# A change to a kernel

A Trainium2 kernel in Tile for eight cores. Each change is traced through the code before it is run; then its result is given, and at the end why.

## The inputs

From the reference program:

~~~python
kernel_name = 'mk_xattn_ffn_d1_seqx_r4_a789c2'
~~~

The reference program's inputs, by name, type and shape, before any split over the cores:

~~~text
x: bfloat16 [4, 512, 256]
ctx_1024: bfloat16 [4, 512, 256]
L0_xattn_Wq: bfloat16 [256, 256]
L0_xattn_bq: bfloat16 [256]
L0_xattn_Wo: bfloat16 [256, 256]
L0_xattn_bo: bfloat16 [256]
L0_ffn_gate_w: bfloat16 [8, 256]
L0_ffn_gate_b: bfloat16 [8]
L0_ffn_w1: bfloat16 [8, 256, 352]
L0_ffn_b1: bfloat16 [8, 352]
L0_ffn_w3: bfloat16 [8, 256, 352]
L0_ffn_b3: bfloat16 [8, 352]
L0_ffn_w2: bfloat16 [8, 352, 256]
L0_ffn_b2: bfloat16 [8, 256]
L0_ffn_sw1: bfloat16 [256, 352]
L0_ffn_sb1: bfloat16 [352]
L0_ffn_sw3: bfloat16 [256, 352]
L0_ffn_sb3: bfloat16 [352]
L0_ffn_sw2: bfloat16 [352, 256]
L0_ffn_sb2: bfloat16 [256]
~~~

## The kernel

This version passes the check below.

~~~python
from concourse import mybir
import concourse.bass as bass
from concourse.masks import make_identity
BF = mybir.dt.bfloat16
F32 = mybir.dt.float32
U32 = mybir.dt.uint32
I32 = mybir.dt.int32
AF = mybir.ActivationFunctionType
OP = mybir.AluOpType
AX = mybir.AxisListType
ENG = mybir.EngineType
EPS = 1e-5
NCH = 25
GROUPS = [list(range(8))]
QLIM, KSCALE = 160.0, 0.4375
def input_shard_spec():
    return {
        "x": (("core_a", "core_b"), "hbm", None),
        "ctx_1024": (("core_a", "core_b"), None, None),
    }
def nosync(tc, a, b, why):
    tc.add_manual_dep(
        a.ins, b.ins.name,
        mybir.DependencyInfo(mybir.DependencyClass.NoSync, mybir.DependencyReason.DATA),
        reason=why,
    )
def kernel(tc, ins, outs):
    nc = tc.nc
    x, ctx = ins["x"], ins["ctx_1024"]
    Wq, bq, Wo, bo = (ins["L0_xattn_" + n] for n in ("Wq", "bq", "Wo", "bo"))
    P = {n: ins["L0_ffn_" + n] for n in ("gate_w", "gate_b", "w1", "b1", "w3", "b3", "w2", "b2", "sw1", "sb1", "sw3", "sb3", "sw2", "sb2")}
    out = outs[0]
    with (
        tc.sbuf_pool(name="cst", bufs=1) as cst,
        tc.sbuf_pool(name="wrk", bufs=2) as wrk,
        tc.psum_pool(name="ps", bufs=1) as ps,
    ):
        def T(shape, dt, name, pool=cst, **k):
            return pool.tile(shape, dt, name=name, **k)
        def SC(dt=F32):
            return ps.tile([128, 1024 if dt == F32 else 2048], dt, name="sc", tag="sc", bufs=2)
        def FB(dt=F32):
            return ps.tile([128, 512 if dt == F32 else 1024], dt, name="fb", tag="fb", bufs=2)
        def MB(dt=F32):
            return ps.tile([128, 512 if dt == F32 else 1024], dt, name="mb", tag="mb", bufs=1)
        def OB(dt=F32):
            return ps.tile([128, 512 if dt == F32 else 1024], dt, name="ob", tag="ob", bufs=1)
        xs = T([128, 2, 256], BF, "xs")
        cx = T([128, 4, 256], BF, "cx")
        wq = T([128, 2, 256], BF, "wq")
        wo = T([128, 2, 256], BF, "wo")
        rq = T([2, 128], BF, "rq")
        rows = T([64, 128], BF, "rows")
        bob = T([128, 256], BF, "bob")
        gbb = T([128, 8], BF, "gbb")
        gw = T([8, 256], BF, "gw")
        b2a = T([128, 256], BF, "b2a")
        nc.scalar.dma_start(out=xs[:], in_=x[0].rearrange("(j p) d -> p j d", p=128))
        nc.sync.dma_start(out=cx[:], in_=ctx[0].rearrange("(j p) d -> p j d", p=128))
        nc.sync.dma_start(out=wq[:], in_=Wq[:, :].rearrange("(k p) d -> p k d", p=128))
        nc.sync.dma_start(out=rq[:], in_=bq[:].rearrange("(k p) -> k p", p=128))
        nc.scalar.preload_act_table_set("natural_log_exp_and_others")
        ident = T([128, 128], BF, "ident")
        make_identity(nc, ident[:])
        epst = T([128, 1], F32, "epst")
        nc.vector.memset(epst[:], EPS)
        mask = T([128, 8, 128], BF, "mask")
        nc.vector.memset(mask[:], 1.0)
        for hs in (0, 4):
            m = mask[:, hs:hs + 4, :]
            nc.gpsimd.affine_select(out=m, in_=m, compare_op=OP.is_ge, fill=0.0, base=-16 * hs,
                                    pattern=[[-16, 4], [0, 128]], channel_multiplier=1)
            nc.gpsimd.affine_select(out=m, in_=m, compare_op=OP.is_ge, fill=0.0, base=16 * hs + 15,
                                    pattern=[[16, 4], [0, 128]], channel_multiplier=-1)
        vaug = T([128, 4, 16, 17], BF, "vaug")
        nc.vector.memset(vaug[:, :, :, 16:17], 1.0)
        nc.vector.memset(rows[:], 0.0)
        nc.vector.memset(b2a[:], 0.0)
        ones = T([128, 1], BF, "ones")
        nc.vector.memset(ones[:], 1.0)
        iota8 = T([128, 8], F32, "iota8")
        nc.gpsimd.iota(iota8[:], pattern=[[1, 8]], base=0, channel_multiplier=0, allow_small_or_imprecise_dtypes=True)
        w1 = T([128, 2, 3168], BF, "w1")
        w3 = T([128, 2, 3168], BF, "w3")
        w2 = T([128, NCH, 256], BF, "w2")
        nc.sync.dma_start(out=wo[:], in_=Wo[:, :].rearrange("(k p) d -> p k d", p=128))
        nc.sync.dma_start(out=bob[:], in_=bo[:].partition_broadcast(128))
        nc.sync.dma_start(out=gw[:], in_=P["gate_w"][:, :])
        for w, src in ((w1, "sw1"), (w3, "sw3")):
            nc.sync.dma_start(out=w[:, :, 2816:3168], in_=P[src][:, :].rearrange("(k p) h -> p k h", p=128))
        nc.sync.dma_start(out=rows[2:24, :], in_=P["b1"][:, :].flatten().rearrange("(c p) -> c p", p=128))
        nc.sync.dma_start(out=rows[24:26, :], in_=P["sb1"][0:256].rearrange("(c p) -> c p", p=128))
        nc.sync.dma_start(out=rows[26:27, 0:96], in_=P["sb1"][256:352].rearrange("(c p) -> c p", p=96))
        nc.sync.dma_start(out=rows[27:49, :], in_=P["b3"][:, :].flatten().rearrange("(c p) -> c p", p=128))
        nc.sync.dma_start(out=rows[49:51, :], in_=P["sb3"][0:256].rearrange("(c p) -> c p", p=128))
        nc.sync.dma_start(out=rows[51:52, 0:96], in_=P["sb3"][256:352].rearrange("(c p) -> c p", p=96))
        nc.sync.dma_start(out=gbb[:], in_=P["gate_b"][:].partition_broadcast(128))
        for e0 in (0, 2, 4, 6):
            for w, src in ((w1, "w1"), (w3, "w3")):
                for k in range(2):
                    nc.sync.dma_start(
                        out=w[:, k, e0 * 352:(e0 + 2) * 352].rearrange("p (e h) -> p e h", e=2),
                        in_=P[src][e0:e0 + 2, k * 128:(k + 1) * 128, :].rearrange("e p h -> p e h"),
                    )
        nc.sync.dma_start(out=w2[:, 22:24, :], in_=P["sw2"][0:256, :].rearrange("(c p) d -> p c d", p=128))
        nc.sync.dma_start(out=w2[0:96, 24, :], in_=P["sw2"][256:352, :])
        nc.sync.dma_start(out=b2a[0:8, :], in_=P["b2"][:, :])
        nc.sync.dma_start(out=b2a[8:9, :], in_=P["sb2"][:].unsqueeze(0))
        w2f = P["w2"][:, :, :].rearrange("e h d -> (e h) d")
        for a, b in ((0, 11), (11, 22)):
            nc.sync.dma_start(out=w2[:, a:b, :], in_=w2f[a * 128:b * 128, :].rearrange("(c p) d -> p c d", p=128))
        st = T([128, 2, 6], F32, "st")
        mv = T([128, 2, 2], F32, "mv")
        rstd = T([128, 2], F32, "rstd")
        xn = T([128, 2, 256], BF, "xn")
        xnT = T([128, 2, 2, 128], BF, "xnT")
        QT = T([128, 2, 2, 128], BF, "QT")
        KT = T([128, 2, 512], BF, "KT")
        bqb = T([128, 2], BF, "bqb")
        bq32 = T([128, 2], F32, "bq32")
        Qb = [[T([128, 8, 128], BF, f"Qb{j}{c}") for c in range(2)] for j in range(2)]
        ctT = T([128, 2, 512], BF, "ctT")
        def xnorm(j):
            nc.vector.bn_stats(st[:, j, :], xs[:, j, :])
            nc.vector.bn_aggr(mv[:, j, :], st[:, j, :])
            nc.scalar.activation(rstd[:, j:j + 1], mv[:, j, 1:2], AF.Ln, bias=epst[:])
            nc.scalar.activation(rstd[:, j:j + 1], rstd[:, j:j + 1], AF.Exp, scale=-0.5)
            nc.vector.tensor_scalar(xn[:, j, :], xs[:, j, :], mv[:, j, 0:1], rstd[:, j:j + 1], OP.subtract, OP.mult)
        def xtrans(j):
            p = FB(BF)
            for k in range(2):
                nc.tensor.transpose(p[:, k * 128:(k + 1) * 128], xn[:, j, k * 128:(k + 1) * 128], ident[:])
            nc.vector.tensor_copy(xnT[:, j, :, :].rearrange("p k t -> p (k t)"), p[:, 0:256])
        def qproj(j, c, mul):
            q = FB()
            for k in range(2):
                nc.tensor.matmul(q[:, 0:128], wq[:, k, c * 128:(c + 1) * 128], xnT[:, j, k, :], start=k == 0, stop=k == 1)
            nc.vector.tensor_scalar(QT[:, j, c, :], q[:, 0:128], bq32[:, c:c + 1], None, OP.add)
            for hs in (0, 4):
                mul.tensor_tensor(Qb[j][c][:, hs:hs + 4, :], QT[:, j, c, :].unsqueeze(1).to_broadcast([128, 4, 128]),
                                  mask[:, hs:hs + 4, :], OP.mult)
        def kproj(c, kps):
            for k in range(2):
                nc.tensor.matmul(kps[:, c * 512:(c + 1) * 512], wq[:, k, c * 128:(c + 1) * 128], ctT[:, k, :], start=k == 0, stop=k == 1)
            nc.scalar.copy(KT[:, c, :], kps[:, c * 512:(c + 1) * 512])
        xnorm(0)
        ctp = [OB(BF), MB(BF)]
        for k in range(2):
            for t in range(4):
                nc.tensor.transpose(ctp[k][:, t * 128:(t + 1) * 128], cx[:, t, k * 128:(k + 1) * 128], ident[:])
        xtrans(0)
        nc.scalar.copy(ctT[:, 0, :], ctp[0][:, 0:512])
        nc.vector.tensor_copy(ctT[:, 1, :], ctp[1][:, 0:512])
        bp = OB(BF)
        nc.tensor.transpose(bp[:, 0:2], rq[:], ident[0:2, 0:2])
        nc.vector.tensor_copy(bq32[:], bp[:, 0:2])
        nc.vector.tensor_copy(bqb[:], bp[:, 0:2])
        kps = SC()
        kproj(0, kps)
        qproj(0, 0, nc.vector)
        kproj(1, kps)
        vps = SC()
        for t in range(4):
            for k in range(2):
                nc.tensor.matmul(vps[:, t * 256:(t + 1) * 256], ctT[:, k, t * 128:(t + 1) * 128], wq[:, k, :], start=k == 0, stop=k == 1)
        for t in range(4):
            nc.vector.tensor_copy(vaug[:, t, :, 0:16], vps[:, t * 256:(t + 1) * 256].rearrange("p (h d) -> p h d", d=16))
        qproj(0, 1, nc.vector)
        xnorm(1)
        xtrans(1)
        for c in range(2):
            qproj(1, c, nc.gpsimd)
        sqK = T([128, 2, 512], BF, "sqK")
        sqQ = T([128, 2, 2, 128], BF, "sqQ")
        indK = T([128, 8], BF, "indK")
        nc.gpsimd.tensor_tensor(sqK[:], KT[:], KT[:], OP.mult)
        nc.gpsimd.tensor_tensor(sqQ[:], QT[:], QT[:], OP.mult)
        nc.vector.tensor_scalar(indK[:], mask[:, :, 0], KSCALE, None, OP.mult)
        gp = MB()
        for c in range(2):
            for t in range(4):
                i = c * 4 + t
                nc.tensor.matmul(gp[:, i * 8:(i + 1) * 8], sqK[:, c, t * 128:(t + 1) * 128], indK[:], start=True, stop=True)
            for j in range(2):
                i = 8 + c * 2 + j
                nc.tensor.matmul(gp[:, i * 8:(i + 1) * 8], sqQ[:, j, c, :], mask[:, :, 0], start=True, stop=True)
        gm = T([128, 1], F32, "gm")
        gf = T([128, 1], BF, "gf")
        gi = T([1, 1], I32, "gi")
        nc.vector.tensor_reduce(gm[:], gp[:, 0:96], AX.X, OP.max)
        nc.vector.tensor_scalar(gf[:], gm[:], QLIM, None, OP.is_gt)
        gp = MB()
        nc.tensor.matmul(gp[0:1, 0:1], gf[:], ones[:], start=True, stop=True)
        nc.vector.tensor_copy(gi[:], gp[0:1, 0:1])
        unsafe = nc.values_load(gi[0:1, 0:1], engines=[ENG.PE, ENG.DVE, ENG.Activation], min_val=0, max_val=128)
        cbp = MB()
        for c in range(2):
            nc.tensor.matmul(cbp[:, 0:256], bqb[:, c:c + 1].to_broadcast([128, 128]), wo[:, c, :], start=c == 0, stop=c == 1)
        cB = T([128, 256], F32, "cB")
        nc.vector.tensor_tensor(cB[:], cbp[:, 0:256], bob[:], OP.add)
        xr = T([128, 2, 256], F32, "xr")
        for j in range(2):
            nc.gpsimd.tensor_tensor(xr[:, j, :], xs[:, j, :], cB[:], OP.add)
        U = [T([128, NCH, 128], BF, f"U{j}") for j in range(2)]
        H = [T([128, NCH, 128], BF, f"H{j}") for j in range(2)]
        rwp = [T([128, 128], BF, f"rwp{j}") for j in range(2)]
        for j in range(2):
            nc.gpsimd.memset(U[j][:, 24, :], 0.0)
            nc.gpsimd.memset(rwp[j][:], 0.0)
            nc.gpsimd.memset(rwp[j][:, 8:9], 1.0)
        x2 = [T([128, 256], F32, f"x2{j}") for j in range(2)]
        x2T = [T([128, 2, 128], BF, f"x2T{j}") for j in range(2)]
        rw = [T([128, 8], F32, f"rw{j}") for j in range(2)]
        rwT = [T([128, 128], BF, f"rwT{j}") for j in range(2)]
        biasT = T([128, 64], F32, "biasT")
        gwT = T([128, 2, 8], BF, "gwT")
        def small_transposes():
            rps = MB(BF)
            for k in range(2):
                nc.tensor.transpose(rps[:, 64 + 8 * k:72 + 8 * k], gw[:, k * 128:(k + 1) * 128], ident[0:8, 0:8])
            nc.vector.tensor_copy(gwT[:], rps[:, 64:80].rearrange("p (k e) -> p k e", k=2))
            rps = MB(BF)
            nc.tensor.transpose(rps[:, 0:64], rows[:], ident[0:64, 0:64])
            nc.vector.tensor_copy(biasT[:], rps[:, 0:64])
        def normalise(at, o):
            ov = o[:, 0:272].rearrange("p (h d) -> p h d", d=17)
            rs = T([128, 16], F32, "rs", wrk)
            nc.vector.reciprocal(rs[:], ov[:, :, 16])
            nc.vector.tensor_tensor(at[:].rearrange("p (h d) -> p h d", d=16), ov[:, :, 0:16],
                                    rs[:].unsqueeze(2).to_broadcast([128, 16, 16]), OP.mult)
        def attention(j):
            o = OB()
            ov = o[:, 0:272].rearrange("p (h d) -> p h d", d=17)
            for s in range(4):
                c, hs = s // 2, (s % 2) * 4
                pt = T([128, 4, 512], BF, "pt", wrk)
                for p2 in range(2):
                    sc = SC()
                    for i in range(2):
                        t = 2 * p2 + i
                        nc.tensor.matmul(sc[:, i * 512:(i + 1) * 512], KT[:, c, t * 128:(t + 1) * 128],
                                         Qb[j][c][:, hs:hs + 4, :].rearrange("p h q -> p (h q)"), start=True, stop=True)
                    nc.scalar.activation(pt[:, 2 * p2:2 * p2 + 2, :], sc[:].rearrange("p (t n) -> p t n", t=2), AF.Exp, scale=0.25)
                for h in range(4):
                    for t in range(4):
                        nc.tensor.matmul(ov[:, 4 * s + h, :], pt[:, t, h * 128:(h + 1) * 128], vaug[:, t, 4 * s + h, :],
                                         start=t == 0, stop=t == 3)
            at = T([128, 256], BF, "at", wrk)
            normalise(at, o)
            with tc.If(unsafe > 0, preferred_fallthrough_block=False):
                o = OB()
                ov = o[:, 0:272].rearrange("p (h d) -> p h d", d=17)
                for h in range(16):
                    s = MB()
                    nc.tensor.matmul(s[:], Qb[j][h // 8][:, h % 8, :], KT[:, h // 8, :], start=True, stop=True)
                    mx = T([128, 1], F32, "mx", wrk)
                    pn = T([128, 512], BF, "pn", wrk)
                    pT = T([128, 4, 128], BF, "pT", wrk)
                    nc.vector.tensor_reduce(mx[:], s[:], AX.X, OP.max)
                    nc.vector.tensor_scalar(mx[:], mx[:], -0.25, None, OP.mult)
                    nc.scalar.activation(pn[:], s[:], AF.Exp, bias=mx[:], scale=0.25)
                    tp = MB(BF)
                    for t in range(4):
                        nc.tensor.transpose(tp[:, t * 128:(t + 1) * 128], pn[:, t * 128:(t + 1) * 128], ident[:])
                    nc.vector.tensor_copy(pT[:].rearrange("p t q -> p (t q)"), tp[:, 0:512])
                    for t in range(4):
                        nc.tensor.matmul(ov[:, h, :], pT[:, t, :], vaug[:, t, h, :], start=t == 0, stop=t == 3)
                normalise(at, o)
            return at
        def mid(j, at):
            tp = MB(BF)
            aT = T([128, 2, 128], BF, "aT", wrk)
            for k in range(2):
                nc.tensor.transpose(tp[:, k * 128:(k + 1) * 128], at[:, k * 128:(k + 1) * 128], ident[:])
            nc.vector.tensor_copy(aT[:].rearrange("p k t -> p (k t)"), tp[:, 0:256])
            op = MB()
            for k in range(2):
                nc.tensor.matmul(op[:, 0:256], aT[:, k, :], wo[:, k, :], start=k == 0, stop=k == 1)
            nc.vector.tensor_tensor(x2[j][:], op[:, 0:256], xr[:, j, :], OP.add)
            s2 = T([128, 6], F32, "s2", wrk)
            m2 = T([128, 2], F32, "m2", wrk)
            r2 = T([128, 1], F32, "r2", wrk)
            nc.vector.bn_stats(s2[:], x2[j][:])
            nc.vector.bn_aggr(m2[:], s2[:])
            nc.scalar.activation(r2[:], m2[:, 1:2], AF.Ln, bias=epst[:])
            nc.scalar.activation(r2[:], r2[:], AF.Exp, scale=-0.5)
            x2n = T([128, 256], BF, "x2n", wrk)
            nc.vector.tensor_scalar(x2n[:], x2[j][:], m2[:, 0:1], r2[:], OP.subtract, OP.mult)
            tp = MB(BF)
            for k in range(2):
                nc.tensor.transpose(tp[:, k * 128:(k + 1) * 128], x2n[:, k * 128:(k + 1) * 128], ident[:])
            nc.vector.tensor_copy(x2T[j][:].rearrange("p k t -> p (k t)"), tp[:, 0:256])
            xf = T([128, 256], F32, "xf", wrk)
            xl = T([128, 256], BF, "xl", wrk)
            xlT = T([128, 2, 128], BF, "xlT", wrk)
            nc.gpsimd.tensor_scalar(xf[:], x2[j][:], m2[:, 0:1], r2[:], OP.subtract, OP.mult)
            nc.gpsimd.tensor_tensor(xl[:], xf[:], x2n[:], OP.subtract)
            tp = MB(BF)
            for k in range(2):
                nc.tensor.transpose(tp[:, k * 128:(k + 1) * 128], xl[:, k * 128:(k + 1) * 128], ident[:])
            nc.vector.tensor_copy(xlT[:].rearrange("p k t -> p (k t)"), tp[:, 0:256])
            lg = MB()
            for n, (v, k) in enumerate([(v, k) for v in (x2T[j], xlT) for k in range(2)]):
                nc.tensor.matmul(lg[:, 0:8], v[:, k, :], gwT[:, k, :], start=n == 0, stop=n == 3)
            nm = T([128, 1], F32, "nm", wrk)
            ex = T([128, 8], F32, "ex", wrk)
            se = T([128, 1], F32, "se", wrk)
            sm = T([128, 8], F32, "sm", wrk)
            bi = T([128, 8], F32, "bi", wrk)
            t8 = T([128, 8], F32, "t8", wrk)
            i8 = T([128, 8], U32, "i8", wrk)
            f2 = T([128, 2], F32, "f2", wrk)
            r0 = T([128, 8], F32, "r0", wrk)
            nc.vector.tensor_reduce(nm[:], lg[:, 0:8], AX.X, OP.max, negate=True)
            e = nc.scalar.activation(ex[:], lg[:, 0:8], AF.Exp, bias=nm[:], accum_out=se[:])
            nc.vector.reciprocal(se[:], se[:])
            nc.vector.tensor_scalar(sm[:], ex[:], se[:], None, OP.mult)
            nc.vector.tensor_tensor(bi[:], sm[:], gbb[:], OP.add)
            nc.vector.max(t8[:], bi[:])
            nc.vector.max_index(i8[:], t8[:], bi[:])
            nc.vector.tensor_copy(f2[:], i8[:, 0:2])
            nc.vector.scalar_tensor_tensor(r0[:], iota8[:], f2[:, 0:1], sm[:], OP.is_equal, OP.mult)
            nc.vector.scalar_tensor_tensor(rw[j][:], iota8[:], f2[:, 1:2], sm[:], OP.is_equal, OP.mult)
            nc.vector.tensor_tensor(rw[j][:], rw[j][:], r0[:], OP.add)
            nc.vector.tensor_copy(rwp[j][:, 0:8], rw[j][:])
            tp = MB(BF)
            nc.tensor.transpose(tp[:, 0:128], rwp[j][:], ident[:])
            nc.vector.tensor_copy(rwT[j][:], tp[:, 0:128])
            return e
        def layer1(j, units, on_act):
            n = 0
            for kind, cs in units:
                f = SC() if kind == "sc" else FB()
                w = len(cs)
                for i, c in enumerate(cs):
                    m = 96 if c == 24 else 128
                    for g, wt in enumerate((w3, w1)):
                        for k in range(2):
                            nc.tensor.matmul(f[0:m, (g * w + i) * 128:(g * w + i + 1) * 128], wt[:, k, c * 128:c * 128 + m],
                                             x2T[j][:, k, :], start=k == 0, stop=k == 1)
                for i, c in enumerate(cs):
                    m = 96 if c == 24 else 128
                    tb = T([128, 128], BF, "tb", wrk, bufs=8)
                    b3c, b1c = biasT[0:m, 27 + c:28 + c], biasT[0:m, 2 + c:3 + c]
                    fb = f[0:m, i * 128:(i + 1) * 128]
                    if on_act(n):
                        nc.scalar.activation(tb[0:m, :], fb, AF.Identity, bias=b3c)
                    else:
                        nc.vector.tensor_scalar(tb[0:m, :], fb, b3c, None, OP.add)
                    nc.vector.scalar_tensor_tensor(U[j][0:m, c, :], f[0:m, (w + i) * 128:(w + i + 1) * 128], b1c, tb[0:m, :], OP.add, OP.mult)
                    n += 1
        def silu(j, c0, c1, after):
            a = nc.scalar.activation(H[j][:, c0:c1, :], U[j][:, c0:c1, :], AF.Silu)
            nosync(tc, a, after, "silu table after the exps")
        cuts = {352 * e // 128: (352 * e % 128, i) for i, e in enumerate((1, 2, 3, 5, 6, 7))}
        w2lo = T([128, 6, 256], BF, "w2lo")
        w2hi = T([128, 6, 256], BF, "w2hi")
        def split_w2():
            for c, (r, i) in cuts.items():
                nc.gpsimd.affine_select(out=w2lo[:, i, :], in_=w2[:, c, :], compare_op=OP.is_ge, fill=0.0,
                                        base=r - 1, pattern=[[0, 256]], channel_multiplier=-1)
                nc.gpsimd.affine_select(out=w2hi[:, i, :], in_=w2[:, c, :], compare_op=OP.is_ge, fill=0.0,
                                        base=-r, pattern=[[0, 256]], channel_multiplier=1)
        def layer2(j):
            z = MB()
            for c in (22, 23, 24):
                m = 96 if c == 24 else 128
                nc.tensor.matmul(z[:, 0:256], H[j][0:m, c, :], w2[0:m, c, :], start=c == 22, stop=False)
            nc.tensor.matmul(z[:, 0:256], rwT[j][:], b2a[:], start=False, stop=True)
            acc = T([128, 256], F32, "acc", wrk)
            nc.vector.tensor_tensor(acc[:], z[:, 0:256], x2[j][:], OP.add)
            fin = T([128, 256], BF, f"fin{j}")
            for e2 in range(4):
                oe = OB() if e2 % 2 == 0 else MB()
                for e in (2 * e2, 2 * e2 + 1):
                    lo, hi = 352 * e, 352 * (e + 1)
                    parts = []
                    for c in range(lo // 128, (hi + 127) // 128):
                        w = w2[:, c, :]
                        if c in cuts:
                            w = (w2hi if c * 128 < lo else w2lo)[:, cuts[c][1], :]
                        parts.append((c, w))
                    oo = oe[:, (e % 2) * 256:(e % 2) * 256 + 256]
                    for n, (c, w) in enumerate(parts):
                        nc.tensor.matmul(oo, H[j][:, c, :], w, start=n == 0, stop=n == len(parts) - 1)
                    nc.vector.scalar_tensor_tensor(fin[:] if e == 7 else acc[:], oo, rw[j][:, e:e + 1], acc[:], OP.mult, OP.add)
            return fin
        every = [T([128, 8, 256], BF, f"every{j}") for j in range(2)]
        def send(j, fin):
            with tc.collective(replica_groups=GROUPS, shared_outs=[every[j][:]], sems=1) as cc:
                (recv,) = cc.sems
                cc.remote_dma_broadcast_einops(every[j][:], fin[:], remote_sem=recv, repeat="R p f -> S p R f")
                cc.wait_inc(recv, 16, acquire=[every[j][:]])
            nc.sync.dma_start(out=out[:].flatten_outer_dims().rearrange("(r j p) d -> p j r d", j=2, p=128)[:, j], in_=every[j][:])
        UA = [("fb", (22, 23)), ("fb", (24,))] + [("fb", (c, c + 1)) for c in range(0, 22, 2)]
        UB = [("sc", (22, 23, 24)), ("fb", (0, 1)), ("sc", (2, 3, 4, 5)), ("fb", (6, 7)), ("sc", (8, 9, 10, 11)),
              ("fb", (12, 13)), ("sc", (14, 15, 16, 17)), ("fb", (18, 19)), ("fb", (20, 21))]
        SILU = ((22, 25), (0, 6), (6, 12), (12, 17), (17, 22))
        at0 = attention(0)
        small_transposes()
        with tc.high_priority():
            mid(0, at0)
        at1 = attention(1)
        layer1(0, UA, lambda n: n >= 14)
        split_w2()
        with tc.high_priority():
            last = mid(1, at1)
        for c0, c1 in SILU:
            silu(0, c0, c1, last)
        f0 = layer2(0)
        send(0, f0)
        layer1(1, UB, lambda n: True)
        for c0, c1 in SILU:
            silu(1, c0, c1, last)
        f1 = layer2(1)
        send(1, f1)
~~~

## The check

Each version is built for the chip and then run in the instruction-level simulator with its race detector on. The run must end, and the outputs must be finite and agree with the reference within bounds. A version can fail by a data race, a semaphore race, a deadlock, NaN or inf, wrong values, a read of memory that it has not written, or a refusal by the build. The simulator fills memory that was never written with NaN and refuses most reads of bytes that still belong to an earlier tile. Tile gives a tile its slot at its first write; tiles of one tag take their slots in the order in which the code first writes them, while other ready work may be reordered; a deadlock over slots is found when the kernel is built.

## Change 1, to the kernel above

~~~diff
--- before.py
+++ after.py
@@ -11,6 +11,7 @@
 ENG = mybir.EngineType
 EPS = 1e-5
 NCH = 25
+WARM = 7
 GROUPS = [list(range(8))]
 QLIM, KSCALE = 160.0, 0.4375
 def input_shard_spec():
@@ -109,150 +110,148 @@
         w2f = P["w2"][:, :, :].rearrange("e h d -> (e h) d")
         for a, b in ((0, 11), (11, 22)):
             nc.sync.dma_start(out=w2[:, a:b, :], in_=w2f[a * 128:b * 128, :].rearrange("(c p) d -> p c d", p=128))
+        zero = T([128, 512], BF, "zero")
+        nc.vector.memset(zero[:], 0.0)
         st = T([128, 2, 6], F32, "st")
         mv = T([128, 2, 2], F32, "mv")
         rstd = T([128, 2], F32, "rstd")
         xn = T([128, 2, 256], BF, "xn")
-        xnT = T([128, 2, 2, 128], BF, "xnT")
-        QT = T([128, 2, 2, 128], BF, "QT")
-        KT = T([128, 2, 512], BF, "KT")
+        xnT = [T([128, 2, 128], BF, f"xnT{j}") for j in range(2)]
+        QT = [[T([128, 128], BF, f"QT{j}{c}") for c in range(2)] for j in range(2)]
+        KT = [T([128, 512], BF, f"KT{c}") for c in range(2)]
         bqb = T([128, 2], BF, "bqb")
         bq32 = T([128, 2], F32, "bq32")
-        Qb = [[T([128, 8, 128], BF, f"Qb{j}{c}") for c in range(2)] for j in range(2)]
-        ctT = T([128, 2, 512], BF, "ctT")
-        def xnorm(j):
-            nc.vector.bn_stats(st[:, j, :], xs[:, j, :])
-            nc.vector.bn_aggr(mv[:, j, :], st[:, j, :])
-            nc.scalar.activation(rstd[:, j:j + 1], mv[:, j, 1:2], AF.Ln, bias=epst[:])
-            nc.scalar.activation(rstd[:, j:j + 1], rstd[:, j:j + 1], AF.Exp, scale=-0.5)
-            nc.vector.tensor_scalar(xn[:, j, :], xs[:, j, :], mv[:, j, 0:1], rstd[:, j:j + 1], OP.subtract, OP.mult)
-        def xtrans(j):
-            p = FB(BF)
-            for k in range(2):
-                nc.tensor.transpose(p[:, k * 128:(k + 1) * 128], xn[:, j, k * 128:(k + 1) * 128], ident[:])
-            nc.vector.tensor_copy(xnT[:, j, :, :].rearrange("p k t -> p (k t)"), p[:, 0:256])
-        def qproj(j, c, mul):
-            q = FB()
-            for k in range(2):
-                nc.tensor.matmul(q[:, 0:128], wq[:, k, c * 128:(c + 1) * 128], xnT[:, j, k, :], start=k == 0, stop=k == 1)
-            nc.vector.tensor_scalar(QT[:, j, c, :], q[:, 0:128], bq32[:, c:c + 1], None, OP.add)
-            for hs in (0, 4):
-                mul.tensor_tensor(Qb[j][c][:, hs:hs + 4, :], QT[:, j, c, :].unsqueeze(1).to_broadcast([128, 4, 128]),
-                                  mask[:, hs:hs + 4, :], OP.mult)
-        def kproj(c, kps):
-            for k in range(2):
-                nc.tensor.matmul(kps[:, c * 512:(c + 1) * 512], wq[:, k, c * 128:(c + 1) * 128], ctT[:, k, :], start=k == 0, stop=k == 1)
-            nc.scalar.copy(KT[:, c, :], kps[:, c * 512:(c + 1) * 512])
-        xnorm(0)
-        ctp = [OB(BF), MB(BF)]
-        for k in range(2):
-            for t in range(4):
-                nc.tensor.transpose(ctp[k][:, t * 128:(t + 1) * 128], cx[:, t, k * 128:(k + 1) * 128], ident[:])
-        xtrans(0)
-        nc.scalar.copy(ctT[:, 0, :], ctp[0][:, 0:512])
-        nc.vector.tensor_copy(ctT[:, 1, :], ctp[1][:, 0:512])
-        bp = OB(BF)
-        nc.tensor.transpose(bp[:, 0:2], rq[:], ident[0:2, 0:2])
-        nc.vector.tensor_copy(bq32[:], bp[:, 0:2])
-        nc.vector.tensor_copy(bqb[:], bp[:, 0:2])
-        kps = SC()
-        kproj(0, kps)
-        qproj(0, 0, nc.vector)
-        kproj(1, kps)
-        vps = SC()
-        for t in range(4):
-            for k in range(2):
-                nc.tensor.matmul(vps[:, t * 256:(t + 1) * 256], ctT[:, k, t * 128:(t + 1) * 128], wq[:, k, :], start=k == 0, stop=k == 1)
-        for t in range(4):
-            nc.vector.tensor_copy(vaug[:, t, :, 0:16], vps[:, t * 256:(t + 1) * 256].rearrange("p (h d) -> p h d", d=16))
-        qproj(0, 1, nc.vector)
-        xnorm(1)
-        xtrans(1)
-        for c in range(2):
-            qproj(1, c, nc.gpsimd)
-        sqK = T([128, 2, 512], BF, "sqK")
-        sqQ = T([128, 2, 2, 128], BF, "sqQ")
+        Qb = [[[T([128, 4, 128], BF, f"Qb{j}{c}{h}") for h in range(2)] for c in range(2)] for j in range(2)]
+        ctT = [T([128, 512], BF, f"ctT{k}") for k in range(2)]
+        sqK = [T([128, 512], BF, f"sqK{c}") for c in range(2)]
+        sqQ = [[T([128, 128], BF, f"sqQ{j}{c}") for c in range(2)] for j in range(2)]
         indK = T([128, 8], BF, "indK")
-        nc.gpsimd.tensor_tensor(sqK[:], KT[:], KT[:], OP.mult)
-        nc.gpsimd.tensor_tensor(sqQ[:], QT[:], QT[:], OP.mult)
-        nc.vector.tensor_scalar(indK[:], mask[:, :, 0], KSCALE, None, OP.mult)
-        gp = MB()
-        for c in range(2):
-            for t in range(4):
-                i = c * 4 + t
-                nc.tensor.matmul(gp[:, i * 8:(i + 1) * 8], sqK[:, c, t * 128:(t + 1) * 128], indK[:], start=True, stop=True)
-            for j in range(2):
-                i = 8 + c * 2 + j
-                nc.tensor.matmul(gp[:, i * 8:(i + 1) * 8], sqQ[:, j, c, :], mask[:, :, 0], start=True, stop=True)
         gm = T([128, 1], F32, "gm")
         gf = T([128, 1], BF, "gf")
         gi = T([1, 1], I32, "gi")
-        nc.vector.tensor_reduce(gm[:], gp[:, 0:96], AX.X, OP.max)
-        nc.vector.tensor_scalar(gf[:], gm[:], QLIM, None, OP.is_gt)
-        gp = MB()
-        nc.tensor.matmul(gp[0:1, 0:1], gf[:], ones[:], start=True, stop=True)
-        nc.vector.tensor_copy(gi[:], gp[0:1, 0:1])
-        unsafe = nc.values_load(gi[0:1, 0:1], engines=[ENG.PE, ENG.DVE, ENG.Activation], min_val=0, max_val=128)
-        cbp = MB()
-        for c in range(2):
-            nc.tensor.matmul(cbp[:, 0:256], bqb[:, c:c + 1].to_broadcast([128, 128]), wo[:, c, :], start=c == 0, stop=c == 1)
         cB = T([128, 256], F32, "cB")
-        nc.vector.tensor_tensor(cB[:], cbp[:, 0:256], bob[:], OP.add)
         xr = T([128, 2, 256], F32, "xr")
-        for j in range(2):
-            nc.gpsimd.tensor_tensor(xr[:, j, :], xs[:, j, :], cB[:], OP.add)
         U = [T([128, NCH, 128], BF, f"U{j}") for j in range(2)]
         H = [T([128, NCH, 128], BF, f"H{j}") for j in range(2)]
         rwp = [T([128, 128], BF, f"rwp{j}") for j in range(2)]
-        for j in range(2):
-            nc.gpsimd.memset(U[j][:, 24, :], 0.0)
-            nc.gpsimd.memset(rwp[j][:], 0.0)
-            nc.gpsimd.memset(rwp[j][:, 8:9], 1.0)
         x2 = [T([128, 256], F32, f"x2{j}") for j in range(2)]
         x2T = [T([128, 2, 128], BF, f"x2T{j}") for j in range(2)]
         rw = [T([128, 8], F32, f"rw{j}") for j in range(2)]
         rwT = [T([128, 128], BF, f"rwT{j}") for j in range(2)]
         biasT = T([128, 64], F32, "biasT")
         gwT = T([128, 2, 8], BF, "gwT")
-        def small_transposes():
+        for j in range(2):
+            nc.gpsimd.memset(U[j][:, 24, :], 0.0)
+            nc.gpsimd.memset(rwp[j][:], 0.0)
+            nc.gpsimd.memset(rwp[j][:, 8:9], 1.0)
+        def xstats(j):
+            nc.vector.bn_stats(st[:, j, :], xs[:, j, :])
+            nc.vector.bn_aggr(mv[:, j, :], st[:, j, :])
+            nc.scalar.activation(rstd[:, j:j + 1], mv[:, j, 1:2], AF.Ln, bias=epst[:])
+            nc.scalar.activation(rstd[:, j:j + 1], rstd[:, j:j + 1], AF.Exp, scale=-0.5)
+        def xnorm(j):
+            nc.vector.tensor_scalar(xn[:, j, :], xs[:, j, :], mv[:, j, 0:1], rstd[:, j:j + 1], OP.subtract, OP.mult)
+        def xtrans(j):
+            p = MB(BF)
+            for k in range(2):
+                nc.tensor.transpose(p[:, k * 128:(k + 1) * 128], xn[:, j, k * 128:(k + 1) * 128], ident[:])
+            nc.vector.tensor_copy(xnT[j][:].rearrange("p k t -> p (k t)"), p[:, 0:256])
+        def qproj(j, c, pool):
+            q = pool()
+            for k in range(2):
+                nc.tensor.matmul(q[:, 0:128], wq[:, k, c * 128:(c + 1) * 128], xnT[j][:, k, :], start=k == 0, stop=k == 1)
+            nc.vector.tensor_scalar(QT[j][c][:], q[:, 0:128], bq32[:, c:c + 1], None, OP.add)
+        def qmask(j, c, h, eng):
+            eng.tensor_tensor(Qb[j][c][h][:], QT[j][c][:].unsqueeze(1).to_broadcast([128, 4, 128]),
+                              mask[:, 4 * h:4 * h + 4, :], OP.mult)
+        def kproj(c):
+            kp = FB()
+            for k in range(2):
+                nc.tensor.matmul(kp[:], wq[:, k, c * 128:(c + 1) * 128], ctT[k][:], start=k == 0, stop=k == 1)
+            return kp
+        def vproj(t2):
+            vp = FB()
+            for t in (2 * t2, 2 * t2 + 1):
+                for k in range(2):
+                    nc.tensor.matmul(vp[:, (t % 2) * 256:(t % 2) * 256 + 256], ctT[k][:, t * 128:(t + 1) * 128], wq[:, k, :], start=k == 0, stop=k == 1)
+            nc.vector.tensor_copy(vaug[:, 2 * t2:2 * t2 + 2, :, 0:16], vp[:].rearrange("p (t h d) -> p t h d", t=2, d=16))
+        def gwt():
             rps = MB(BF)
             for k in range(2):
-                nc.tensor.transpose(rps[:, 64 + 8 * k:72 + 8 * k], gw[:, k * 128:(k + 1) * 128], ident[0:8, 0:8])
-            nc.vector.tensor_copy(gwT[:], rps[:, 64:80].rearrange("p (k e) -> p k e", k=2))
+                nc.tensor.transpose(rps[:, 8 * k:8 + 8 * k], gw[:, k * 128:(k + 1) * 128], ident[0:8, 0:8])
+            nc.vector.tensor_copy(gwT[:], rps[:, 0:16].rearrange("p (k e) -> p k e", k=2))
+        def biast():
             rps = MB(BF)
             nc.tensor.transpose(rps[:, 0:64], rows[:], ident[0:64, 0:64])
             nc.vector.tensor_copy(biasT[:], rps[:, 0:64])
+        def residual():
+            cbp = MB()
+            for c in range(2):
+                nc.tensor.matmul(cbp[:, 0:256], bqb[:, c:c + 1].to_broadcast([128, 128]), wo[:, c, :], start=c == 0, stop=c == 1)
+            nc.vector.tensor_tensor(cB[:], cbp[:, 0:256], bob[:], OP.add)
+            for j in range(2):
+                nc.gpsimd.tensor_tensor(xr[:, j, :], xs[:, j, :], cB[:], OP.add)
+        def guard_squares():
+            for c in range(2):
+                nc.gpsimd.tensor_tensor(sqK[c][:], KT[c][:], KT[c][:], OP.mult)
+                for j in range(2):
+                    nc.gpsimd.tensor_tensor(sqQ[j][c][:], QT[j][c][:], QT[j][c][:], OP.mult)
+        def guard_flag():
+            gp = MB()
+            for c in range(2):
+                for t in range(4):
+                    i = c * 4 + t
+                    nc.tensor.matmul(gp[:, i * 8:(i + 1) * 8], sqK[c][:, t * 128:(t + 1) * 128], indK[:], start=True, stop=True)
+                for j in range(2):
+                    i = 8 + c * 2 + j
+                    nc.tensor.matmul(gp[:, i * 8:(i + 1) * 8], sqQ[j][c][:], mask[:, :, 0], start=True, stop=True)
+            nc.vector.tensor_reduce(gm[:], gp[:, 0:96], AX.X, OP.max)
+            nc.vector.tensor_scalar(gf[:], gm[:], QLIM, None, OP.is_gt)
+        def guard_sum():
+            gp = MB()
+            nc.tensor.matmul(gp[0:1, 0:1], gf[:], ones[:], start=True, stop=True)
+            nc.vector.tensor_copy(gi[:], gp[0:1, 0:1])
+        att = {}
+        def S(k):
+            j, s, p2 = k // 8, (k % 8) // 2, k % 2
+            c, h = s // 2, s % 2
+            sc = SC()
+            for i in range(2):
+                t = 2 * p2 + i
+                nc.tensor.matmul(sc[:, i * 512:(i + 1) * 512], KT[c][:, t * 128:(t + 1) * 128],
+                                 Qb[j][c][h][:].rearrange("p h q -> p (h q)"), start=True, stop=True)
+            att[k] = sc
+        def E(k):
+            j, s, p2 = k // 8, (k % 8) // 2, k % 2
+            if p2 == 0:
+                att["pt", j, s] = T([128, 4, 512], BF, "pt", wrk)
+            pt = att["pt", j, s]
+            nc.scalar.activation(pt[:, 2 * p2:2 * p2 + 2, :], att.pop(k)[:].rearrange("p (t n) -> p t n", t=2), AF.Exp, scale=0.25)
+        def PV(k):
+            j, s = k // 8, (k % 8) // 2
+            if s == 0:
+                att["o", j] = OB()
+            ov = att["o", j][:, 0:272].rearrange("p (h d) -> p h d", d=17)
+            pt = att.pop(("pt", j, s))
+            for h in range(4):
+                for t in range(4):
+                    nc.tensor.matmul(ov[:, 4 * s + h, :], pt[:, t, h * 128:(h + 1) * 128], vaug[:, t, 4 * s + h, :],
+                                     start=t == 0, stop=t == 3)
         def normalise(at, o):
             ov = o[:, 0:272].rearrange("p (h d) -> p h d", d=17)
             rs = T([128, 16], F32, "rs", wrk)
             nc.vector.reciprocal(rs[:], ov[:, :, 16])
             nc.vector.tensor_tensor(at[:].rearrange("p (h d) -> p h d", d=16), ov[:, :, 0:16],
                                     rs[:].unsqueeze(2).to_broadcast([128, 16, 16]), OP.mult)
-        def attention(j):
-            o = OB()
-            ov = o[:, 0:272].rearrange("p (h d) -> p h d", d=17)
-            for s in range(4):
-                c, hs = s // 2, (s % 2) * 4
-                pt = T([128, 4, 512], BF, "pt", wrk)
-                for p2 in range(2):
-                    sc = SC()
-                    for i in range(2):
-                        t = 2 * p2 + i
-                        nc.tensor.matmul(sc[:, i * 512:(i + 1) * 512], KT[:, c, t * 128:(t + 1) * 128],
-                                         Qb[j][c][:, hs:hs + 4, :].rearrange("p h q -> p (h q)"), start=True, stop=True)
-                    nc.scalar.activation(pt[:, 2 * p2:2 * p2 + 2, :], sc[:].rearrange("p (t n) -> p t n", t=2), AF.Exp, scale=0.25)
-                for h in range(4):
-                    for t in range(4):
-                        nc.tensor.matmul(ov[:, 4 * s + h, :], pt[:, t, h * 128:(h + 1) * 128], vaug[:, t, 4 * s + h, :],
-                                         start=t == 0, stop=t == 3)
-            at = T([128, 256], BF, "at", wrk)
-            normalise(at, o)
+        def finish_attention(j):
+            at = att["at", j] = T([128, 256], BF, "at", wrk)
+            normalise(at, att["o", j])
             with tc.If(unsafe > 0, preferred_fallthrough_block=False):
                 o = OB()
                 ov = o[:, 0:272].rearrange("p (h d) -> p h d", d=17)
                 for h in range(16):
                     s = MB()
-                    nc.tensor.matmul(s[:], Qb[j][h // 8][:, h % 8, :], KT[:, h // 8, :], start=True, stop=True)
+                    nc.tensor.matmul(s[:], Qb[j][h // 8][h // 4 % 2][:, h % 4, :], KT[h // 8][:], start=True, stop=True)
                     mx = T([128, 1], F32, "mx", wrk)
                     pn = T([128, 512], BF, "pn", wrk)
                     pT = T([128, 4, 128], BF, "pT", wrk)
@@ -266,13 +265,16 @@
                     for t in range(4):
                         nc.tensor.matmul(ov[:, h, :], pT[:, t, :], vaug[:, t, h, :], start=t == 0, stop=t == 3)
                 normalise(at, o)
-            return at
-        def mid(j, at):
-            tp = MB(BF)
+        def mid(j):
+            def turn(dst, src):
+                tp = MB(BF)
+                for k in range(2):
+                    nc.tensor.transpose(tp[:, k * 128:(k + 1) * 128], src[:, k * 128:(k + 1) * 128], ident[:])
+                nc.vector.tensor_copy(dst[:].rearrange("p k t -> p (k t)"), tp[:, 0:256])
+            at = att["at", j]
             aT = T([128, 2, 128], BF, "aT", wrk)
-            for k in range(2):
-                nc.tensor.transpose(tp[:, k * 128:(k + 1) * 128], at[:, k * 128:(k + 1) * 128], ident[:])
-            nc.vector.tensor_copy(aT[:].rearrange("p k t -> p (k t)"), tp[:, 0:256])
+            turn(aT, at)
+            yield "aT"
             op = MB()
             for k in range(2):
                 nc.tensor.matmul(op[:, 0:256], aT[:, k, :], wo[:, k, :], start=k == 0, stop=k == 1)
@@ -282,23 +284,22 @@
             r2 = T([128, 1], F32, "r2", wrk)
             nc.vector.bn_stats(s2[:], x2[j][:])
             nc.vector.bn_aggr(m2[:], s2[:])
+            yield "x2"
             nc.scalar.activation(r2[:], m2[:, 1:2], AF.Ln, bias=epst[:])
             nc.scalar.activation(r2[:], r2[:], AF.Exp, scale=-0.5)
+            yield "r2"
             x2n = T([128, 256], BF, "x2n", wrk)
             nc.vector.tensor_scalar(x2n[:], x2[j][:], m2[:, 0:1], r2[:], OP.subtract, OP.mult)
-            tp = MB(BF)
-            for k in range(2):
-                nc.tensor.transpose(tp[:, k * 128:(k + 1) * 128], x2n[:, k * 128:(k + 1) * 128], ident[:])
-            nc.vector.tensor_copy(x2T[j][:].rearrange("p k t -> p (k t)"), tp[:, 0:256])
             xf = T([128, 256], F32, "xf", wrk)
             xl = T([128, 256], BF, "xl", wrk)
             xlT = T([128, 2, 128], BF, "xlT", wrk)
             nc.gpsimd.tensor_scalar(xf[:], x2[j][:], m2[:, 0:1], r2[:], OP.subtract, OP.mult)
             nc.gpsimd.tensor_tensor(xl[:], xf[:], x2n[:], OP.subtract)
-            tp = MB(BF)
-            for k in range(2):
-                nc.tensor.transpose(tp[:, k * 128:(k + 1) * 128], xl[:, k * 128:(k + 1) * 128], ident[:])
-            nc.vector.tensor_copy(xlT[:].rearrange("p k t -> p (k t)"), tp[:, 0:256])
+            yield "x2n"
+            turn(x2T[j], x2n)
+            yield "x2T"
+            turn(xlT, xl)
+            yield "xlT"
             lg = MB()
             for n, (v, k) in enumerate([(v, k) for v in (x2T[j], xlT) for k in range(2)]):
                 nc.tensor.matmul(lg[:, 0:8], v[:, k, :], gwT[:, k, :], start=n == 0, stop=n == 3)
@@ -312,24 +313,34 @@
             f2 = T([128, 2], F32, "f2", wrk)
             r0 = T([128, 8], F32, "r0", wrk)
             nc.vector.tensor_reduce(nm[:], lg[:, 0:8], AX.X, OP.max, negate=True)
-            e = nc.scalar.activation(ex[:], lg[:, 0:8], AF.Exp, bias=nm[:], accum_out=se[:])
+            yield "logits"
+            att["exp", j] = nc.scalar.activation(ex[:], lg[:, 0:8], AF.Exp, bias=nm[:], accum_out=se[:])
+            yield "ex"
             nc.vector.reciprocal(se[:], se[:])
+            yield
             nc.vector.tensor_scalar(sm[:], ex[:], se[:], None, OP.mult)
+            yield
             nc.vector.tensor_tensor(bi[:], sm[:], gbb[:], OP.add)
+            yield
             nc.vector.max(t8[:], bi[:])
+            yield
             nc.vector.max_index(i8[:], t8[:], bi[:])
+            yield
             nc.vector.tensor_copy(f2[:], i8[:, 0:2])
+            yield
             nc.vector.scalar_tensor_tensor(r0[:], iota8[:], f2[:, 0:1], sm[:], OP.is_equal, OP.mult)
             nc.vector.scalar_tensor_tensor(rw[j][:], iota8[:], f2[:, 1:2], sm[:], OP.is_equal, OP.mult)
+            yield
             nc.vector.tensor_tensor(rw[j][:], rw[j][:], r0[:], OP.add)
+            yield
             nc.vector.tensor_copy(rwp[j][:, 0:8], rw[j][:])
+            yield
             tp = MB(BF)
             nc.tensor.transpose(tp[:, 0:128], rwp[j][:], ident[:])
             nc.vector.tensor_copy(rwT[j][:], tp[:, 0:128])
-            return e
-        def layer1(j, units, on_act):
-            n = 0
-            for kind, cs in units:
+            yield "rw"
+        def layer1(j, units):
+            for kind, cs, eng in units:
                 f = SC() if kind == "sc" else FB()
                 w = len(cs)
                 for i, c in enumerate(cs):
@@ -343,15 +354,15 @@
                     tb = T([128, 128], BF, "tb", wrk, bufs=8)
                     b3c, b1c = biasT[0:m, 27 + c:28 + c], biasT[0:m, 2 + c:3 + c]
                     fb = f[0:m, i * 128:(i + 1) * 128]
-                    if on_act(n):
+                    if eng == "act":
                         nc.scalar.activation(tb[0:m, :], fb, AF.Identity, bias=b3c)
                     else:
                         nc.vector.tensor_scalar(tb[0:m, :], fb, b3c, None, OP.add)
                     nc.vector.scalar_tensor_tensor(U[j][0:m, c, :], f[0:m, (w + i) * 128:(w + i + 1) * 128], b1c, tb[0:m, :], OP.add, OP.mult)
-                    n += 1
-        def silu(j, c0, c1, after):
+                yield
+        def silu(j, c0, c1):
             a = nc.scalar.activation(H[j][:, c0:c1, :], U[j][:, c0:c1, :], AF.Silu)
-            nosync(tc, a, after, "silu table after the exps")
+            nosync(tc, a, att["exp", 1], "silu table after the exps")
         cuts = {352 * e // 128: (352 * e % 128, i) for i, e in enumerate((1, 2, 3, 5, 6, 7))}
         w2lo = T([128, 6, 256], BF, "w2lo")
         w2hi = T([128, 6, 256], BF, "w2hi")
@@ -361,6 +372,7 @@
                                         base=r - 1, pattern=[[0, 256]], channel_multiplier=-1)
                 nc.gpsimd.affine_select(out=w2hi[:, i, :], in_=w2[:, c, :], compare_op=OP.is_ge, fill=0.0,
                                         base=-r, pattern=[[0, 256]], channel_multiplier=1)
+        fin = [T([128, 256], BF, f"fin{j}") for j in range(2)]
         def layer2(j):
             z = MB()
             for c in (22, 23, 24):
@@ -369,22 +381,22 @@
             nc.tensor.matmul(z[:, 0:256], rwT[j][:], b2a[:], start=False, stop=True)
             acc = T([128, 256], F32, "acc", wrk)
             nc.vector.tensor_tensor(acc[:], z[:, 0:256], x2[j][:], OP.add)
-            fin = T([128, 256], BF, f"fin{j}")
-            for e2 in range(4):
-                oe = OB() if e2 % 2 == 0 else MB()
-                for e in (2 * e2, 2 * e2 + 1):
-                    lo, hi = 352 * e, 352 * (e + 1)
-                    parts = []
-                    for c in range(lo // 128, (hi + 127) // 128):
-                        w = w2[:, c, :]
-                        if c in cuts:
-                            w = (w2hi if c * 128 < lo else w2lo)[:, cuts[c][1], :]
-                        parts.append((c, w))
-                    oo = oe[:, (e % 2) * 256:(e % 2) * 256 + 256]
-                    for n, (c, w) in enumerate(parts):
-                        nc.tensor.matmul(oo, H[j][:, c, :], w, start=n == 0, stop=n == len(parts) - 1)
-                    nc.vector.scalar_tensor_tensor(fin[:] if e == 7 else acc[:], oo, rw[j][:, e:e + 1], acc[:], OP.mult, OP.add)
-            return fin
+            yield
+            for e in range(8):
+                if e % 2 == 0:
+                    oe = OB() if e % 4 == 0 else MB()
+                lo, hi = 352 * e, 352 * (e + 1)
+                parts = []
+                for c in range(lo // 128, (hi + 127) // 128):
+                    w = w2[:, c, :]
+                    if c in cuts:
+                        w = (w2hi if c * 128 < lo else w2lo)[:, cuts[c][1], :]
+                    parts.append((c, w))
+                oo = oe[:, (e % 2) * 256:(e % 2) * 256 + 256]
+                for n, (c, w) in enumerate(parts):
+                    nc.tensor.matmul(oo, H[j][:, c, :], w, start=n == 0, stop=n == len(parts) - 1)
+                nc.vector.scalar_tensor_tensor(fin[j][:] if e == 7 else acc[:], oo, rw[j][:, e:e + 1], acc[:], OP.mult, OP.add)
+                yield
         every = [T([128, 8, 256], BF, f"every{j}") for j in range(2)]
         def send(j, fin):
             with tc.collective(replica_groups=GROUPS, shared_outs=[every[j][:]], sems=1) as cc:
@@ -392,25 +404,170 @@
                 cc.remote_dma_broadcast_einops(every[j][:], fin[:], remote_sem=recv, repeat="R p f -> S p R f")
                 cc.wait_inc(recv, 16, acquire=[every[j][:]])
             nc.sync.dma_start(out=out[:].flatten_outer_dims().rearrange("(r j p) d -> p j r d", j=2, p=128)[:, j], in_=every[j][:])
-        UA = [("fb", (22, 23)), ("fb", (24,))] + [("fb", (c, c + 1)) for c in range(0, 22, 2)]
-        UB = [("sc", (22, 23, 24)), ("fb", (0, 1)), ("sc", (2, 3, 4, 5)), ("fb", (6, 7)), ("sc", (8, 9, 10, 11)),
-              ("fb", (12, 13)), ("sc", (14, 15, 16, 17)), ("fb", (18, 19)), ("fb", (20, 21))]
-        SILU = ((22, 25), (0, 6), (6, 12), (12, 17), (17, 22))
-        at0 = attention(0)
-        small_transposes()
-        with tc.high_priority():
-            mid(0, at0)
-        at1 = attention(1)
-        layer1(0, UA, lambda n: n >= 14)
+        def run(g, n=1000):
+            for _ in range(n):
+                if next(g, "end") == "end":
+                    return
+        def until(g, mark):
+            for m in g:
+                if m == mark:
+                    return
+        ordered = tc.manual_schedule(engines={ENG.PE, ENG.Activation, ENG.DVE})
+        ordered.__enter__()
+        junk = FB()
+        for i in range(WARM):
+            nc.tensor.matmul(junk[:], zero[:, 0:128], zero[:], start=True, stop=True)
+        nc.vector.tensor_scalar(indK[:], mask[:, :, 0], KSCALE, None, OP.mult)
+        xstats(0)
+        ctp = SC(BF)
+        for k in range(2):
+            for t in range(4):
+                nc.tensor.transpose(ctp[:, k * 1024 + t * 128:k * 1024 + (t + 1) * 128], cx[:, t, k * 128:(k + 1) * 128], ident[:])
+        nc.scalar.copy(ctT[0][:], ctp[:, 0:512])
+        nc.vector.tensor_copy(ctT[1][:], ctp[:, 1024:1536])
+        xnorm(0)
+        xtrans(0)
+        kp0 = kproj(0)
+        nc.scalar.copy(KT[0][:], kp0[:])
+        bp = OB(BF)
+        nc.tensor.transpose(bp[:, 0:2], rq[:], ident[0:2, 0:2])
+        nc.vector.tensor_copy(bq32[:], bp[:, 0:2])
+        nc.vector.tensor_copy(bqb[:], bp[:, 0:2])
+        qproj(0, 0, MB)
+        qmask(0, 0, 0, nc.vector)
+        S(0)
+        kp1 = kproj(1)
+        qmask(0, 0, 1, nc.vector)
+        nc.vector.tensor_copy(KT[1][:], kp1[:])
+        E(0)
+        S(1)
+        E(1)
+        vproj(0)
+        qproj(0, 1, MB)
+        qmask(0, 1, 0, nc.vector)
+        S(2)
+        E(2)
+        vproj(1)
+        xstats(1)
+        xnorm(1)
+        S(3)
+        PV(1)
+        qmask(0, 1, 1, nc.vector)
+        E(3)
+        xtrans(1)
+        S(4)
+        E(4)
+        qproj(1, 0, MB)
+        qmask(1, 0, 0, nc.gpsimd)
+        qmask(1, 0, 1, nc.gpsimd)
+        S(5)
+        PV(3)
+        E(5)
+        qproj(1, 1, MB)
+        qmask(1, 1, 0, nc.gpsimd)
+        qmask(1, 1, 1, nc.gpsimd)
+        S(6)
+        E(6)
+        residual()
+        guard_squares()
+        gwt()
+        S(7)
+        PV(5)
+        E(7)
+        biast()
+        S(8)
+        guard_flag()
+        E(8)
+        S(9)
+        PV(7)
+        guard_sum()
+        unsafe = nc.values_load(gi[0:1, 0:1], engines=[ENG.PE, ENG.DVE, ENG.Activation], min_val=0, max_val=128)
+        finish_attention(0)
+        m0 = mid(0)
+        E(9)
+        S(10)
+        until(m0, "aT")
+        E(10)
+        S(11)
+        PV(9)
+        until(m0, "x2")
+        E(11)
+        until(m0, "r2")
+        S(12)
+        until(m0, "x2n")
+        E(12)
+        until(m0, "x2T")
+        S(13)
+        PV(11)
+        UA = [("fb", (22, 23), "dve"), ("fb", (24,), "dve")] + [("fb", (c, c + 1), "dve" if c < 4 else "act") for c in range(0, 22, 2)]
+        la = layer1(0, UA)
+        run(la, 1)
+        E(13)
+        S(14)
+        run(la, 1)
+        E(14)
+        S(15)
+        PV(13)
+        until(m0, "xlT")
+        run(la, 1)
+        E(15)
+        until(m0, "logits")
+        run(la, 1)
+        until(m0, "ex")
+        PV(15)
+        finish_attention(1)
+        m1 = mid(1)
+        run(la, 1)
+        until(m1, "aT")
+        run(la, 2)
+        until(m1, "x2")
+        run(la, 1)
+        until(m1, "r2")
+        run(la, 2)
+        until(m1, "x2n")
+        run(la, 1)
+        until(m1, "x2T")
         split_w2()
-        with tc.high_priority():
-            last = mid(1, at1)
-        for c0, c1 in SILU:
-            silu(0, c0, c1, last)
-        f0 = layer2(0)
-        send(0, f0)
-        layer1(1, UB, lambda n: True)
-        for c0, c1 in SILU:
-            silu(1, c0, c1, last)
-        f1 = layer2(1)
-        send(1, f1)
+        run(la, 1)
+        UB = [("sc", (22, 23, 24), "act"), ("fb", (0, 1), "act"), ("sc", (2, 3, 4, 5), "act"), ("fb", (6, 7), "act"), ("sc", (8, 9, 10, 11), "act"),
+              ("fb", (12, 13), "act"), ("sc", (14, 15, 16, 17), "act"), ("fb", (18, 19), "act"), ("fb", (20, 21), "act")]
+        lb = layer1(1, UB)
+        until(m1, "xlT")
+        run(la)
+        until(m1, "logits")
+        run(lb, 1)
+        until(m1, "ex")
+        until(m0, "rw")
+        silu(0, 22, 25)
+        silu(0, 0, 6)
+        run(lb, 1)
+        l2a = layer2(0)
+        run(l2a, 3)
+        silu(0, 6, 12)
+        run(lb, 1)
+        run(l2a, 2)
+        until(m1, "rw")
+        silu(0, 12, 17)
+        run(lb, 1)
+        run(l2a, 2)
+        silu(0, 17, 22)
+        run(lb, 1)
+        run(l2a, 2)
+        silu(1, 22, 25)
+        run(lb, 1)
+        run(l2a)
+        silu(1, 0, 6)
+        run(lb, 1)
+        l2b = layer2(1)
+        run(l2b, 3)
+        silu(1, 6, 12)
+        run(lb, 1)
+        run(l2b, 2)
+        silu(1, 12, 17)
+        run(lb)
+        run(l2b, 2)
+        silu(1, 17, 22)
+        run(l2b)
+        ordered.__exit__(None, None, None)
+        send(0, fin[0])
+        send(1, fin[1])
~~~

### Trace

1. The diff in order.
   - `WARM = 7`; a `zero` tile with a memset.
   - `xnT`, `QT`, `KT`, `Qb`, `ctT`, `sqK`, `sqQ` are split into lists.
   - `xtrans` and `qproj` move to MB, `kproj` and `vproj` to FB.
   - The guard, residual and transposes become functions.
   - `attention` splits into `S`, `E`, `PV`, `finish_attention`.
   - `mid`, `layer1`, `layer2` become generators; `fin` becomes a list.
   - A `tc.manual_schedule` over PE, Activation and DVE surrounds a hand order. Both `send` calls come after it.

2. PSUM size. SC holds 2 × 4 KiB, FB 2 × 2 KiB, MB and OB 2 KiB each: 16 KiB, exactly the 8 banks. `SC(BF)` is 2048 × 2 B = 4 KiB. In `ctp` column `k * 1024` starts the second bank, so `ctp[:, 0:512]` (Activation) and `ctp[:, 1024:1536]` (DVE) lie in different banks. No collision there.

3. With three engines in a fixed order, can an SC slot deadlock? SC tiles in first-write order are ctp, S(0), S(1), S(2) and so on. S(1) takes ctp's slot after the two ctT copies, both issued earlier. S(k) takes the slot of S(k-2) and needs E(k-2). S(2) follows E(0) and E(1); S(4) follows E(3); S(8) follows E(7); S(10) follows E(9); S(13) follows E(12); S(15) follows E(14). Each E needs only its own S. Closed.

4. The two `pt` slots. The even E(2s) writes a new pt and needs the PV of s-2. E(4) needs PV(1), issued after S(3); E(6) needs PV(3), after S(5); E(8) needs PV(5); E(10) PV(7); E(12) PV(9), issued before E(11); E(14) PV(11). In turn PV(1) needs E(0), E(1); PV(3) needs E(3), issued before S(4); PV(15) needs E(15), issued before. No wait points forward.

5. Does PV read `vaug` before it is written? PV(1) reads t = 0..3. `vproj(0)` and `vproj(1)` write t 0-1 and 2-3, both before PV(1); column 16 comes from the memset. `vp` is 512 columns = 2·16·16, matching the rearrange. Its two accumulation groups share a bank, but the first closes (k = 1) before the second starts, so cleared bits harm nothing under the Trainium skill's PSUM page.

6. Qb and KT by index. S(0), S(1): `Qb[0][0][0]`, `KT[0]`. S(2), S(3): `Qb[0][0][1]`, written after S(0) is issued and before S(1). S(4): `Qb[0][1][0]` and `KT[1]`, both earlier. S(6): `Qb[0][1][1]`, masked after PV(1). S(8)..S(15): `Qb[1]` masked on GpSimd, SBUF operands only, issued before S(6). The branch uses `Qb[j][h // 8][h // 4 % 2][:, h % 4, :]`: h = 0 gives 0,0,0; h = 7 gives 0,1,3; h = 15 gives 1,1,3. Correct.

7. FB: junk, kp0, kp1, vp0, vp1, then layer units. junk has no reader, so its slot frees after its own matmuls; kp1 takes it. vp0 needs kp0's Activation copy, vp1 needs kp1's DVE copy, both issued before. junk reads `zero`, memset earlier. Fine.

8. MB has one slot; is one live when another is first written? xtrans, qproj, residual, gwt, biast, guard_flag and guard_sum each write and read their tile within one call. In `mid` each tile ends inside its stage, except `lg`: it is read by the reduce before "logits" and again by `activation(ex...)` after it. For m0 only `run(la, 1)` (FB) stands between; for m1 only `run(lb, 1)`, whose unit 0 is "sc". No MB write intervenes.

9. MB in layer2. `run(l2a, 3)` gives z, e0, e1; z is read by `acc` before the first yield. `run(l2a, 2)` gives e2, e3 on MB, complete, and only then does `until(m1, "rw")` take MB. e4, e5 use OB, e6, e7 MB. l2b starts after l2a ends. OB: bp, o of j = 0, the branch, o of j = 1 at PV(9) after `finish_attention(0)`, the branch, then layer2. Each has its reads issued before the next write.

10. Does layer2 read H before silu writes it? e1 ends at chunk 5 after silu(0, 6); e3 ends at 10 after (6, 12); e5 (1760..2112) ends at 16 after (12, 17); e7 ends at 21 after (17, 22). `rwT[0]` is done by `until(m0, "rw")`, `rwT[1]` before l2b. Closed for both token tiles.

11. U before silu, tile 1. The lb units issued before silu(1, 22, 25) are 0 to 4 (22-24, 0-1, 2-5, 6-7, 8-11); unit 5 precedes silu(1, 0, 6), unit 6 comes after it. silu(6, 12) has units 3, 4. silu(12, 17) needs 14-16 in unit 6, issued. `run(lb)` finishes 20-21 before silu(17, 22). Tile 0: `run(la)` finishes all 13 units first. Rows 96-127 of chunk 24 are zeroed by GpSimd.

12. `nosync` reads `att["exp", 1]`, set by `until(m1, "ex")` before the first silu; the edge agrees with Activation order. Two-deep `wrk` tags: m0's late tiles (sm, t8, f2) are first written before m1's, since m1 stops at "ex"; at most two instances live per tag.

13. GpSimd is not in the manual order. PE at `guard_flag` waits for sqK and sqQ, which need KT and QT, all issued earlier; xr needs cB, issued in `residual`. split_w2 needs only DMAs. The added GpSimd work touches no PSUM. No cycle. `x2T[0]` and `biasT` precede la; `x2T[1]` precedes lb; gwT precedes the logits.

14. S(9)'s scores stay live across the branch of `finish_attention(0)`, which uses only OB and MB; E(9) reads them afterwards. `unsafe` is assigned before its closure is called. Both sends read `fin`, separate tiles written in full at e == 7. SBUF grows by about 1 KiB for `zero`; the rest is split at equal size.

15. Weighing: no access lacks a writer and no fixed-order wait points forward. The riskiest new access is `lg` in the one MB slot, read after a yield; it closes because only FB and SC units run between `until(m0, "logits")` and `until(m0, "ex")`, and the same for m1. What remains is the unseen behaviour of the branch inside the manual schedule. The forecast is a pass.

Verdict before the run: it passes the check (chance of passing: 83 in 100).

### Result

The version passed the check.

## Why change 1 passed

A near version deadlocked:

~~~text
concourse.bass_interp.DeadlockException: Deadlock detected!
Tile mb_1584 (needed by I-1585, InstMatmult from kernel.py::339) is waiting for a slot of tag 'mb' (without tag= or offset=, a tile's tag is its name) of pool 'ps' (bufs=1); all of that tag's slots are held by mb_1568.
If the tiles on a line above must be live at the same time, raise bufs= for their tag or give some of them another tag.
Core 0, ins I-1586, InstTensorCopy from kernel.py::340 deadlocked waiting for instruction I-1585, InstMatmult from kernel.py::339 to complete in instruction I-1586
[cut]
~~~

From that version to this one:

~~~diff
--- before.py
+++ after.py
@@ -543,5 +543,5 @@
         run(lb, 1)
         l2a = layer2(0)
-        run(l2a, 2)
+        run(l2a, 3)
         silu(0, 6, 12)
         run(lb, 1)
@@ -560,5 +560,5 @@
         run(lb, 1)
         l2b = layer2(1)
-        run(l2b, 2)
+        run(l2b, 3)
         silu(1, 6, 12)
         run(lb, 1)
~~~

The place most likely to break is the single `mb` slot while `layer2(0)` and `mid(1)` interleave. The pair e2, e3 shares one tile, `oe = OB() if e % 4 == 0 else MB()`, yet a `yield` follows every expert. `until(m1, "rw")` then writes another MB tile, for the transpose of `rwp[1]`. PE and DVE keep the written order.

Here `run(l2a, 3)` issues z, e0 and e1, so the next `run(l2a, 2)` issues e2 and e3 whole; both reads of `oe` precede the transpose.

In the near version `run(l2a, 2)` stopped after z and e0. The next pair was e1, e2, leaving e3 behind `until(m1, "rw")`. The transpose waited for a slot that only e3's later PE and DVE work could free. The second differing line, for `l2b`, is not needed against this fault: no other MB tile is written while `layer2(1)` runs.

The message names `mb_1584` waiting on `mb_1568`. Lines 339 and 340, counted from the diff, are the transpose of `rwp[j]` and its copy, so `mb_1584` is `tp`; the count makes `mb_1568` the tile `oe`: four matmuls for e2, one DVE accumulation and ten DVE routing instructions fill 1569 to 1583, then come I-1585 and its copy I-1586.

The one slot and its holder come from the message; a tile keeps its slot until its last access, because its release waits for all its accessors; the fixed order comes from `tc.manual_schedule` in the code. The near version gave no program, so nothing was run.

On a chip. No chip run of this version is shown, and a pass in the simulator leaves that open.

The trace in hindsight. The forecast was right. Step 9 decided it: "`run(l2a, 2)` gives e2, e3 on MB, complete, and only then does `until(m1, "rw")` take MB", exactly the order that the near version lost. No step that the result turns on is false. Two phrases are loose: step 1 says that the transposes become functions, but `small_transposes` already was one and is split into `gwt` and `biast`; step 3 says that each E needs only its own S, which holds for SC alone, since step 4 adds the PV that frees its `pt` slot. Step 15 ranked `lg` as the riskiest access, while the near version broke on `oe`, which step 9 had already closed. Step 15 also left open the branch inside the manual schedule, whose builder behaviour is not printed; the result settles that it builds and that the kernel with it passes in the simulator, not that the branch was taken there.

To carry over. When a generator yields between two halves of one PSUM tile from a one-slot tag under a fixed engine order, count the yields each `run` consumes and check that no other tile of that tag is written before the second half is read.
